# A change to a kernel

A Trainium2 kernel in raw Bass. Each change is traced through the code before it is run; then its result is given, and at the end why.

## The inputs

From the reference program:

~~~python
kernel_name = 'mk_seq_preln_d1_jaxref_r4_938cf9'
~~~

The reference program's inputs, by name, type and shape:

~~~text
L0_attn_hidden_states: float32 [8, 512, 512]
L0_attn_wq_a: float32 [384, 512]
L0_attn_q_norm_w: float32 [384]
L0_attn_wq_b: float32 [3072, 384]
L0_attn_wkv_a: float32 [192, 512]
L0_attn_kv_norm_w: float32 [128]
L0_attn_wkv_b: float32 [4096, 128]
L0_attn_wo: float32 [512, 2048]
L0_ffn_gate_w: float32 [512, 1536]
L0_ffn_up_w: float32 [512, 1536]
L0_ffn_down_w: float32 [1536, 512]
L0_ffn_gate_scale: float32 [1536]
L0_ffn_up_scale: float32 [1536]
L0_ffn_down_scale: float32 [512]
~~~

## The kernel

This version passes the check below. Parts that the changes do not touch are left out, as marked.

~~~python
from contextlib import ExitStack
import concourse.bass as bass
import numpy as np
from concourse import mybir
F32 = mybir.dt.float32
F16 = mybir.dt.float16
F8 = mybir.dt.float8e4
I32 = mybir.dt.int32
U16 = mybir.dt.uint16
ALU = mybir.AluOpType
ACT = mybir.ActivationFunctionType
AX_X = mybir.AxisListType.X
P = 128
B, S, H = 8, 512, 512
NH = 16
QL, KL = 384, 128
DN, DR, DV = 128, 64, 128
DQK = DN + DR
FF = 1536
NT = S // P
NK = H // P
NQ = QL // P
NF = FF // P
HR = DR // 2
EPS_LN = 1e-5
EPS_RMS = 1e-6
XS = 2.0**6
WS = 2.0**8
QS = 2.0**6
KS = 2.0**6
SQ = 2.0**6
VS = 2.0**8
CS = 2.0**-7
FS = 2.0**4
PBOOST = 2.0**4
EXP_SCALE = float(1.0 / np.sqrt(DQK) / (SQ * KS))
LN_BOOST = float(np.log(PBOOST))
PROJ = 1.0 / (XS * WS)
QDOWN = SQ / (QS * WS)
NA = QL + KL + DR
FC = FF // 2
NC_FF = 3 * NK * FF // FC
assert NC_FF == 2 * (NH - 4)
RSQRT_MAGIC = 0x5F3759DF
RSQRT_OPS = 12
def build(nc, x, w_a, w_pe, w_nope, w_k, w_v, w_o, norm_cols, kv_norm_row, w_ffn,
          gate_scale, up_scale, down_scale, ident_d, cos_d, sin_d, out):
    ctx = ExitStack()
    with ctx:
        def sb(name, shape, dt):
            return ctx.enter_context(nc.sbuf_tensor(name, shape, dt))
        def sem(name):
            return ctx.enter_context(nc.semaphore(name))
        WA = sb("WA", [P, 2, NK, QL + KL + DR], F16)
        WAB = sb("WAB", [P, 2, NH, QL], F16)
        WPE = sb("WPE", [P, 2, NQ, NH * DR], F16)
        WVO = sb("WVO", [P, 2, NH, H], F16)
        WFF = sb("WFF", [P, 3 * NK * FF], F16)
        WG = WFF[:, 0:NK * FF].rearrange("p (k f) -> p k f", k=NK)
        WU = WFF[:, NK * FF:2 * NK * FF].rearrange("p (k f) -> p k f", k=NK)
        WD = WFF[:, 2 * NK * FF:3 * NK * FF].rearrange("p (k f) -> p k f", k=NF)
# ... lines 62 to 77 left out
        esum = sb("esum", [P, 2, NT], F32)
        dsum = sb("dsum", [P, NT], F32)
        rden = sb("rden", [P, NT], F32)
        ARENA_B = 108544
        arena = sb("arena", [P, ARENA_B // 4], F32)
        def carve(at, dt, *shape):
            size = {F32: 4, F16: 2, F8: 1, U16: 2}[dt]
            n = int(np.prod(shape))
            assert at % 4 == 0 and n * size % 4 == 0 and at + n * size <= ARENA_B, (at, shape)
            v = arena[:, at // 4:(at + n * size) // 4]
            if dt is not F32:
                v = v.bitcast(dt)
            if len(shape) == 1:
                return v
            names = "abcde"[:len(shape)]
            return v.rearrange(f"p ({' '.join(names)}) -> p {' '.join(names)}",
                               **{c: s for c, s in zip(names, shape)})
        at = [0]
        def take(nbytes):
            a = at[0]
            at[0] += nbytes
            return a
        o_pbuf = take(24576)
        P32 = carve(o_pbuf, F32, NT, S)
        PH = carve(o_pbuf + 8192, F16, 2, NT, S)
        PL = carve(o_pbuf + 16384, F16, 2, NT, S)
        ROT = carve(o_pbuf, F32, 2, S)
        TRG = carve(o_pbuf + 8192, F32, 2, 2, S)
        TH = carve(o_pbuf, F32, 2, S)
        GT = carve(o_pbuf + 4096, F32, 2, S)
        YT = carve(o_pbuf + 4096, F32, 2, H)
        FT = carve(o_pbuf + 8192, F32, 2, S)
        FU = carve(o_pbuf + 12288, F16, 4, 2, S)
        DSC = carve(o_pbuf + 20480, F32, H)
        o_misc = take(6144)
        CT = carve(o_misc + 4096, F16, 2, S)
        QN = carve(o_misc, F32, NT, QL)
        o_q = take(8192)
        QA = carve(o_q, F16, 2, 2, S)
        Q1 = carve(o_q + 4096, F16, 2, S)
        KRAW = carve(o_q, F32, NT, KL + DR)
        KN, KPE = KRAW[:, :, 0:KL], KRAW[:, :, KL:KL + DR]
        KR = carve(o_q + 3072, F32, NT, DR)
        KTR = carve(o_q + 4096, F32, 4, NT * HR)
        KPN = carve(o_q + 6144, F16, NT, 2 * DR)
        KPL = carve(o_q + 7168, F16, NT, 2 * DR)
        KT = carve(take(2048), F16, 2, S)
        KV = carve(take(2048), F16, 2, NT, KL)
        KA = carve(take(1024), F16, S)
        KB = carve(take(1024), F16, S)
        QT = carve(take(6144), F16, 2, NQ, S)
        o_qpe = take(16384)
        QPE = carve(o_qpe, F16, NH, NT, 2 * DR)
        JUNK = QPE.rearrange("p h t d -> p (h t d)")[:, 0:QL]
        o_xt, o_xr, o_xn = take(8192), take(8192), take(8192)
        PT = carve(take(16384), F16, 2, 2, NT, NT, P)
        XT = carve(o_xt, F16, 2, NK, S)
        XR = carve(o_xr, F32, NT, H)
        XN = carve(o_xn, F32, NT, H)
# ... lines 137 to 152 left out
        bank = [ctx.enter_context(nc.psum_tensor(f"bank{i}", [P, 512], F32)) for i in range(4, 8)]
        SC = ctx.enter_context(nc.psum_tensor("scores", [P, 4, 512], F32))
        BQ, BC, BO, BT = bank
        OBANK = (BO, BT, BC, BO)
        KBANK = (BQ, BT, BC, BO)
        def any_bank(n):
            return SC[:, n, :] if n < 4 else bank[n - 4][:, :]
        s = {n: sem(n) for n in (
# ... lines 161 to 167 left out
            "lat", "qap", "qah", "qal", "mxr", "shift",
            "sp", "ex", "ph", "pl", "den", "rden", "ctp", "cth", "ctl", "outp", "outr",
            "gu", "th", "gt", "ft", "fh", "fl", "dn", "yt", "yo",
        )}
# ... lines 172 to 178 left out
            def __init__(self, eng, name, base):
                self.eng, self.sem, self.base, self.n = eng, s[name], base, 0
            def add(self, ins):
                self.n += 1
                ins.then_inc(self.sem, 1)
            def wait(self):
                self.eng.wait_ge(self.sem, self.base + self.n)
            def link(self, ins):
                self.add(ins)
                self.wait()
        def tile(t):
            return slice(t * P, (t + 1) * P)
        def mul3(pe, dst, ls, rs, first, last):
            pe.matmul(dst, lhsT=ls(0), rhs=rs(0), start=first, stop=False)
            pe.matmul(dst, lhsT=ls(0), rhs=rs(1), start=False, stop=False)
            return pe.matmul(dst, lhsT=ls(1), rhs=rs(0), start=False, stop=last)
        block = ctx.enter_context(nc.Block())
        N_A, N_PE, N_AB, N_VO = NK, NQ, NH // 4 * NQ, NH
        SETUP_N = N_A + N_PE + N_AB + N_VO
        def ab_step(m):
            hq, j = m // NQ, m % NQ
            src = SC[:, 1 + m % 3, :].rearrange("p (h n) -> p h n", h=4)
            return hq, j, src, lambda p: WAB[:, p, 4 * hq:4 * hq + 4, tile(j)], ncol[:, j:j + 1]
        def vo_step(h):
            return (BC, BO)[h % 2][:, :], lambda p: WVO[:, p, h, :], ncol[:, NQ:NQ + 1]
        @block.sync
        def _(sp):
# ... lines 206 to 228 left out
            def rope_rows(i, par):
                if isinstance(i, int):
                    src = QPE[:, i].rearrange("p t d -> p (t d)")
                else:
                    src = QPE.rearrange("p h t d -> p (h t d)")[:, bass.ds(i * (NT * 2 * DR), NT * 2 * DR)]
                sp.sem_inc(s["turn"])
                sp.dma_start_transpose(Q1[:, par, :].rearrange("p (t q) -> p t q", t=NT), src).then_inc(q1_t[par], 16)
# ... lines 236 to 248 left out
            def head(i, base, par, ahead=True):
                g = base + i
                if ahead:
                    sp.wait_ge(s["sp"], NT * g + NT)
                    rope_rows(i + 2, par)
                prob_rows(g, par)
            def weight_chunks(cc):
                for k in range(2):
                    sp.wait_ge(s["f_a"], cc * 2 + (k - 1))
                    sp.wait_ge(s["f_b"], cc * 2 + (k - 1))
                    sp.dma_start(f_ring[k], w_ffn[:, bass.ds(cc * (2 * FC) + k * FC, FC)]).then_inc(f_ld[k], 16)
            def pair_step(base, pair, first, final):
                head(pair * 2, base, 0)
                if first:
                    weight_chunks(pair * 2 - 1)
                head(pair * 2 + 1, base, 1)
                if first and not final:
                    weight_chunks(pair * 2)
            def batch(b, last, first=False):
# ... lines 268 to 285 left out
                head(NH - 1, base, 1, ahead=False)
                sp.wait_ge(s["ctp"], (b + 1) * NH)
                sp.dma_start(DSC, down_scale.rearrange("(a d) -> a d", a=1).broadcast_to((P, H))).then_inc(s["ld_dsc"], 16)
                ob = out.rearrange("b (t p) d -> b p t d", p=P)
# ... lines 290 to 302 left out
        def _(pe):
# ... lines 304 to 316 left out
            def output_weights(h):
                if h == 0:
                    pe.wait_ge(s["kb"], 1)
                elif h == 1:
                    pe.wait_ge(s["ktl"], 1)
                else:
                    pe.wait_ge(s["w_lo"], N_A + N_PE + N_AB + h - 1)
                if h % 4 == 0:
                    pe.wait_ge(ld_o[h // 4], 16)
                pe.matmul((BC, BO)[h % 2][:, :], lhsT=g_v[:, h, :], rhs=g_o[:, h, :],
                          start=True, stop=True).then_inc(s["w_psum"], 1)
            def x_transposes(u, tiles=range(NT)):
                for t in tiles:
                    pe.wait_ge(s["xn"], u * NT + t + 1)
                    for k in range(NK):
                        m = pe.transpose(SC[:, t, tile(k)], XN[:, t, tile(k)], ident[:])
                    m.then_inc(s["xtp"], 1)
            def query_latents(u, t):
                pe.wait_ge(s["xth"], u * NT + t + 1)
                pe.wait_ge(s["xtl"], u * NT + t + 1)
                for k in range(NK):
                    m = mul3(pe, SC[:, t, 0:QL], lambda p: XT[:, p, k, tile(t)], lambda p: WA[:, p, k, 0:QL],
                             k == 0, k == NK - 1)
                m.then_inc(s["qkv"], 1)
            def key_latents(t):
                for k in range(NK):
                    m = mul3(pe, KBANK[t][:, 0:KL + DR], lambda p: XT[:, p, k, tile(t)], lambda p: WA[:, p, k, QL:NA],
                             k == 0, k == NK - 1)
                m.then_inc(s["qkv"], 1)
            def latents(u, t):
                query_latents(u, t)
                key_latents(t)
            def q_transposes(a, t):
                pe.wait_ge(s["qn"], a * NT + t + 1)
                for j in range(NQ):
                    m = pe.transpose(bank[t][:, tile(j)], QN[:, t, tile(j)], ident[:])
                m.then_inc(s["qtp"], 1)
            def keys_and_rotated(a, after, with_weights=False):
# ... lines 355 to 361 left out
                for t in range(NT):
                    pe.transpose(BT[:, 64 * t:64 * t + 64].bitcast(F16), KPN[:, t, :], ident16[:])
                    m = pe.transpose(BC[:, 64 * t:64 * t + 64].bitcast(F16), KPL[:, t, :], ident16[:])
                m.then_inc(s["kpp"], 1)
                for half in range(2):
                    for t in range(NT):
                        if half == 0 and after is not None:
                            pe.wait_ge(s["yt"], after + t + 1)
                        if half:
# ... lines 371 to 380 left out
            def absorb(h, g):
                if not (isinstance(h, int) and h == 0):
                    pe.wait_ge(s["qal"], g)
                if isinstance(h, int):
                    w = lambda p, j: WAB[:, p, h, tile(j)]
                else:
                    w = lambda p, j: WAB[:, p, :, :].rearrange("p h n -> p (h n)")[:, bass.ds(h * QL + j * P, P)]
                for j in range(NQ):
                    m = mul3(pe, BQ[:, :], lambda p: w(p, j), lambda p: QT[:, p, j, :], j == 0, j == NQ - 1)
                m.then_inc(s["qap"], 1)
# ... lines 391 to 405 left out
            def values(b, pair, par):
                g = b * NH + pair * 2 + par
                if not (isinstance(g, int) and g == 0):
                    pe.wait_ge(s["outr"], g * NT)
                pe.wait_ge(p_t[par], (b * (NH // 2) + pair + 1) * 64)
                for j in range(NT):
                    pe.matmul(BC[:, :], lhsT=KV[:, 0, j, :], rhs=PT[:, par, 0, :, j, :], start=(j == 0), stop=False)
                    pe.matmul(BC[:, :], lhsT=KV[:, 1, j, :], rhs=PT[:, par, 0, :, j, :], start=False, stop=False)
                    m = pe.matmul(BC[:, :], lhsT=KV[:, 0, j, :], rhs=PT[:, par, 1, :, j, :], start=False,
                                  stop=(j == NT - 1))
                m.then_inc(s["ctp"], 1)
            def project_out(b, pair, par):
                g, h = b * NH + pair * 2 + par, pair * 2 + par
                pe.wait_ge(s["cth"], g + 1)
                pe.wait_ge(s["ctl"], g + 1)
                if isinstance(h, int):
                    w = lambda p: WVO[:, p, h, :]
                else:
                    w = lambda p: WVO[:, p, :, :].rearrange("p h n -> p (h n)")[:, bass.ds(h * H, H)]
                for t in range(NT):
                    if t == 3:
                        pe.wait_ge(s["outr"], g * NT + 1)
                    mul3(pe, OBANK[t][:, :], lambda p: CT[:, p, tile(t)], w, True, True).then_inc(s["outp"], 1)
            def before(pair, par):
                return (pair, 0) if par else (pair - 1, 1)
            def head_step(b, pair, par, first=False, ahead=True):
                scores(b, pair, par)
                if not first:
                    values(b, *before(pair, par))
                if ahead:
                    absorb(pair * 2 + par + 2, b * NH + pair * 2 + par + 2)
                if not first:
                    project_out(b, *before(pair, par))
# ... lines 439 to 476 left out
            def ffn(b, u, last):
                pe.wait_ge(s["xth"], u * NT + NT - 1)
                pe.wait_ge(s["xtl"], u * NT + NT - 1)
                def first_gate_up():
                    for c0, c1 in ((0, 3 * P), (3 * P, S)):
                        if c0:
                            pe.wait_ge(s["xth"], u * NT + NT)
                            pe.wait_ge(s["xtl"], u * NT + NT)
                        for w, dst in ((WG, BQ), (WU, BC)):
                            for k in range(NK):
                                for p in range(2):
                                    m = pe.matmul(dst[:, c0:c1], lhsT=w[:, k, 0:P], rhs=XT[:, p, k, c0:c1],
                                                  start=(k == 0 and p == 0), stop=(k == NK - 1 and p == 1))
                    m.then_inc(s["gu"], 1)
                def gate_up(c, par):
                    n = b * NF + c
                    if not (isinstance(c, int) and c < 2):
                        pe.wait_ge(s["ft"], n - 1)
                    for w, dst in ((WG, bank[2 * par]), (WU, bank[2 * par + 1])):
                        wf = w.rearrange("p k f -> p (k f)")
                        for k in range(NK):
                            for p in range(2):
                                if isinstance(c, int):
                                    lhs = wf[:, k * FF + c * P:k * FF + (c + 1) * P]
                                else:
                                    lhs = wf[:, bass.ds(c * P + k * FF, P)]
                                m = pe.matmul(dst[:, :], lhsT=lhs, rhs=XT[:, p, k, :],
                                              start=(k == 0 and p == 0), stop=(k == NK - 1 and p == 1))
                    m.then_inc(s["gu"], 1)
                def down(c, slot, first, final):
                    n = b * NF + c
                    pe.wait_ge(s["fh"], n + 1)
                    pe.wait_ge(s["fl"], n + 1)
                    for t in range(NT):
                        wd = WD[:, c, :] if isinstance(c, int) else \
                            WD.rearrange("p k f -> p (k f)")[:, bass.ds(c * H, H)]
                        for p in range(2):
                            m = pe.matmul(SC[:, t, :], lhsT=FU[:, slot, p, tile(t)], rhs=wd,
                                          start=(first and p == 0), stop=(final and p == 1))
                        if final:
                            m.then_inc(s["dn"], 1)
                    if not final:
                        m.then_inc(s["dn"], 1)
                first_gate_up()
                for c in range(1, 4):
                    gate_up(c, c % 2)
                    if c >= 2:
                        down(c - 2, c - 2, c == 2, False)
                with pe.Fori(1, NF // 4) as quad:
                    c = quad * 4
                    for k in range(4):
                        gate_up(c + k, k % 2)
                        down(c + (k - 2), (k - 2) % 4, False, False)
                for half in range(2):
                    if not last:
                        pe.wait_ge(s["ft"], b * NF + NF - 1 + half)
                        q_transposes(b + 1, 2 * half)
                        q_transposes(b + 1, 2 * half + 1)
                    down(NF - 2 + half, (NF - 2 + half) % 4, False, half == 1)
            def batch(b, last, first=False):
                attention(b, last, first)
                if last:
                    pe.wait_ge(s["ph"], (b + 1) * NH * NT)
                    x_transposes(2 * b + 1)
                if first:
                    pe.wait_ge(s["f_free"], NC_FF + 2)
                ffn(b, 2 * b + 1 if last else 2 * b + 2, last)
                if not last:
                    keys_and_rotated(b + 1, b * NT)
            pe.wait_ge(s["ld_id"], 16)
            x_transposes(0)
            pe.wait_ge(s["w_lo"], N_A)
            latents(0, 0)
            pe.wait_ge(s["k_scaled"], 1)
            for m in range(N_AB):
                absorbed_weights(m)
            for t in range(1, NT):
                pe.wait_ge(s["w_lo"], N_A + N_PE + N_AB - 3 + t)
                latents(0, t)
            pe.wait_ge(s["lat"], 2 * NT)
            for t in range(NT):
                q_transposes(0, t)
            pe.wait_ge(s["c_id16"], 1)
            pe.wait_ge(s["ld_v"], 16)
            keys_and_rotated(0, None, with_weights=True)
            batch(0, False, first=True)
            with pe.Fori(1, B - 1) as b:
                batch(b, False)
            batch(B - 1, True)
        @block.scalar
        def _(act):
            def absorbed_hi(m):
                act.wait_ge(s["w_psum"], m + 1)
                _, _, src, dst, scale = ab_step(m)
                act.activation(dst(0), src, ACT.Copy, scale=scale).then_inc(s["w_hi"], 1)
            def output_hi(h):
                act.wait_ge(s["w_psum"], N_AB + h + 1)
                src, dst, scale = vo_step(h)
                act.activation(dst(0), src, ACT.Copy, scale=scale).then_inc(s["w_hi"], 1)
            def round_chunk(pair, k):
                c = pair * 4 + (k - 4)
                act.wait_ge(f_ld[k % 2], pair * 32 + (16 * (k // 2) - 16))
                act.wait_ge(s["f_free"], c + 2)
                act.wait_ge(s["f_a"], c + 1)
                act.copy(tick[:, 2 + k % 2:3 + k % 2], ncol[:, 0:1])
                act.activation(f_b8[k % 2], f_ring[k % 2], ACT.Copy, scale=0.5, saturate=False).then_inc(s["f_b"], 1)
                act.activation(f_a16, f_a8[k % 2], ACT.Copy).then_inc(s["f_aw"], 1)
                act.wait_ge(s["f_b"], c + 1)
                act.copy(tick[:, 4 + k % 2:5 + k % 2], ncol[:, 0:1])
                act.activation(f_b16[k % 2], f_b8[k % 2], ACT.Copy, scale=2.0).then_inc(s["f_bw"], 1)
            def x_hi(u, tiles=range(NT)):
                for t in tiles:
                    act.wait_ge(s["xtp"], u * NT + t + 1)
                    act.activation(XT[:, 0, :, tile(t)], SC[:, t, :].rearrange("p (k n) -> p k n", k=NK), ACT.Copy,
                                   scale=XS).then_inc(s["xth"], 1)
            def query_latents(a, t):
                act.wait_ge(s["qkv"], a * (2 * NT) + (2 * t + 1))
                if t > 0:
                    act.wait_ge(s["ssq"], a * (2 * NT) + 2 * t)
                act.activation(JUNK, SC[:, t, 0:QL], ACT.Square, scale=float(PROJ / np.sqrt(QL)),
                               accum_out=ss[:, t, 0:1]).then_inc(s["ssq"], 1)
                act.activation(QN[:, t, :], SC[:, t, 0:QL], ACT.Copy).then_inc(s["lat"], 1)
            def key_latents(a, t):
                act.wait_ge(s["qkv"], a * (2 * NT) + (2 * t + 2))
                act.wait_ge(s["ssq"], a * (2 * NT) + (2 * t + 1))
                act.activation(JUNK[:, 0:KL], KBANK[t][:, 0:KL], ACT.Square, scale=float(PROJ / np.sqrt(KL)),
                               accum_out=ss[:, t, 1:2]).then_inc(s["ssq"], 1)
                act.activation(KRAW[:, t, :], KBANK[t][:, 0:KL + DR], ACT.Copy).then_inc(s["lat"], 1)
            def latents(a, t):
                query_latents(a, t)
                key_latents(a, t)
            def keys_hi(a):
                act.wait_ge(s["kn"], a + 1)
                act.activation(KV[:, 0], KN, ACT.Copy, scale=KS).then_inc(s["kvh"], 1)
                act.wait_ge(s["kr"], a + 1)
                for half in range(2):
                    act.activation(KPN[:, :, half * DR:(half + 1) * DR], KR, ACT.Copy).then_inc(s["kph"], 1)
            def q_hi(a):
                for t in range(NT):
                    act.wait_ge(s["qtp"], a * NT + t + 1)
                    act.activation(QT[:, 0, :, tile(t)], bank[t][:, 0:QL].rearrange("p (k n) -> p k n", k=NQ), ACT.Copy,
                                   scale=QS).then_inc(s["qth"], 1)
            def keys_and_rotated(a, with_weights=False):
                act.wait_ge(s["ktp"], a + 1)
                act.activation(KT[:, 0, :], BO[:, :], ACT.Copy, scale=KS).then_inc(s["kth"], 1)
                act.wait_ge(s["kpp"], a + 1)
                act.activation(KA, BT[:, 0:256].bitcast(F16), ACT.Copy).then_inc(s["ka"], 1)
                for n in range(2 * NT):
                    half, t = n // NT, n % NT
                    if with_weights:
                        output_hi(2 * n)
                        output_hi(2 * n + 1)
                    act.wait_ge(s["rot"], a * 4 * NT + 2 * n + 2)
                    act.activation(QPE[:, half * 8:half * 8 + 8, t, DR * (t % 2):DR * (t % 2) + DR],
                                   ROT[:, n % 2].rearrange("p (h d) -> p h d", h=NH // 2), ACT.Copy).then_inc(s["qpeh"], 1)
                    if n == NT - 1:
                        qa_hi(a * NH, 0)
            def qa_hi(g, par):
                act.wait_ge(s["qap"], g + 1)
                act.activation(QA[:, par, 0, :], BQ[:, :], ACT.Copy, scale=QDOWN).then_inc(s["qah"], 1)
            def probs(g, par, first):
                for t in range(NT):
                    act.wait_ge(s["shift"], NT * g + t + 1)
                    if not first and t % 2 == 0:
                        act.wait_ge(s["pl"], 2 * g - 1 + t // 2)
                    act.activation(P32[:, t, :], SC[:, t, :], ACT.Exp, scale=EXP_SCALE, bias=shift[:, t:t + 1],
                                   accum_out=esum[:, par, t:t + 1]).then_inc(s["ex"], 1)
                    act.activation(PH[:, par, t, :], SC[:, t, :], ACT.Exp, scale=EXP_SCALE,
                                   bias=shift[:, t:t + 1]).then_inc(s["ph"], 1)
            def context_hi(g):
                act.wait_ge(s["ctp"], g + 1)
                act.activation(CT[:, 0, :], BC[:, :], ACT.Copy, scale=CS).then_inc(s["cth"], 1)
            def head_step(i, base, par, first=False, ahead=True, chunks=None):
                g = base + i
                probs(g, par, first)
                if not first:
                    context_hi(g - 1)
                if chunks is not None:
                    round_chunk(chunks, 2 * par)
                if ahead:
                    qa_hi(g + 2, par)
                if chunks is not None:
                    round_chunk(chunks, 2 * par + 1)
            def attention(b, first):
                base = b * NH
                qa_hi(base + 1, 1)
                head_step(0, base, 0, first=True)
                head_step(1, base, 1)
                with act.Fori(1, NH // 2 - 1) as pair:
                    i = pair * 2
                    chunks = pair if first else None
                    head_step(i, base, 0, chunks=chunks)
                    head_step(i + 1, base, 1, chunks=chunks)
                head_step(NH - 2, base, 0, ahead=False)
                head_step(NH - 1, base, 1, ahead=False)
            def ffn(b, last):
                def tile_step(c, par, slot):
                    n = b * NF + c
                    act.wait_ge(s["gu"], n + 1)
                    scale = gsc[:, c:c + 1] if isinstance(c, int) else gsc[:, bass.ds(c, 1)]
                    act.activation(TH[:, par, :], bank[2 * par][:, :], ACT.Tanh, scale=scale).then_inc(s["th"], 1)
                    act.wait_ge(s["ft"], n + 1)
                    if not (isinstance(c, int) and c < 4):
                        act.wait_ge(s["dn"], b * (NF - 1 + NT) + c - 3)
                    act.activation(FU[:, slot, 0, :], FT[:, par, :], ACT.Copy).then_inc(s["fh"], 1)
                for c in range(4):
                    tile_step(c, c % 2, c)
                    if c == 2 and not last:
                        keys_hi(b + 1)
                with act.Fori(1, NF // 4) as quad:
                    c = quad * 4
                    for k in range(4):
                        tile_step(c + k, k % 2, k)
            def batch(b, last, first=False):
                attention(b, first)
                if not last:
                    x_hi(2 * b + 1)
                    latents(b + 1, 0)
                context_hi(b * NH + NH - 1)
                if not last:
                    for t in range(1, NT - 1):
                        latents(b + 1, t)
                    query_latents(b + 1, 3)
                    x_hi(2 * b + 2, (0, 1, 2))
                    key_latents(b + 1, 3)
                    x_hi(2 * b + 2, (3,))
                else:
                    x_hi(2 * b + 1)
                ffn(b, last)
                if not last:
                    q_hi(b + 1)
                    keys_and_rotated(b + 1)
            act.wait_ge(s["ld_a"], 16)
            for k in range(N_A):
                act.activation(WA[:, 0, k, :], g_a[:, k, :], ACT.Copy, scale=WS).then_inc(s["w_hi"], 1)
            x_hi(0)
            act.wait_ge(s["ld_pe"], 16)
            act.wait_ge(s["c_cols"], 4)
            for j in range(N_PE):
                act.activation(WPE[:, 0, j, :], g_pe[:, j, :], ACT.Copy,
                               scale=ncol[:, j:j + 1]).then_inc(s["w_hi"], 1)
            latents(0, 0)
            for m in range(N_AB):
                absorbed_hi(m)
            for t in range(1, NT):
                latents(0, t)
            keys_hi(0)
            q_hi(0)
            keys_and_rotated(0, with_weights=True)
            batch(0, False, first=True)
            with act.Fori(1, B - 1) as b:
                batch(b, False)
            batch(B - 1, True)
        @block.vector
        def _(dve):
            def split_lo(dst, src, scale, hi):
                return dve.scalar_tensor_tensor(out=dst, in0=src, scalar=scale, in1=hi, op0=ALU.mult, op1=ALU.subtract)
            def weights_lo(n, src, dst, scale):
                dve.wait_ge(s["w_hi"], n + 1)
                split_lo(dst(1), src, scale, dst(0)).then_inc(s["w_lo"], 1)
            def round_chunk(pair, k):
                dve.wait_ge(f_ld[k % 2], pair * 32 + (16 * (k // 2) - 16))
                dve.memset(tick[:, k % 2:k % 2 + 1], 0.0)
                dve.tensor_scalar(f_a8[k % 2], f_ring[k % 2], 240.0, -240.0, ALU.min, ALU.max,
                                  saturate=False).then_inc(s["f_a"], 1)
            def join_chunk(pair, k):
                c = pair * 4 + (k - 4)
                dve.wait_ge(s["f_bw"], c + 1)
                dve.wait_ge(s["f_free"], c + 2)
                dve.tensor_scalar(f_clip, f_b16[k % 2], 240.0, -240.0, ALU.min, ALU.max).then_inc(s["f_clip"], 1)
                dve.wait_ge(s["f_clip"], c + 1)
                dve.tensor_tensor(f_clip, f_b16[k % 2], f_clip, ALU.subtract).then_inc(s["f_diff"], 1)
                dve.wait_ge(s["f_diff"], c + 1)
                dve.wait_ge(s["f_aw"], c + 1)
                dve.tensor_tensor(WFF[:, bass.ds(c * FC, FC)], f_a16, f_clip, ALU.add).then_inc(s["f_free"], 1)
            def rsqrt(ch, v, n, eps):
                ve, y, t = rs_v[:, 0:n], rs_y[:, 0:n], rs_t[:, 0:n]
                if len(v.shape) == 3:
                    ve, y, t = (q.rearrange("p (a b) -> p a b", a=v.shape[1]) for q in (ve, y, t))
                ch.link(dve.tensor_scalar(ve, v, eps, None, ALU.add))
                ve, y, t = rs_v[:, 0:n], rs_y[:, 0:n], rs_t[:, 0:n]
                ch.link(dve.tensor_scalar(t.bitcast(I32), ve.bitcast(I32), 1, None, ALU.logical_shift_right))
                ch.link(dve.tensor_scalar(y.bitcast(I32), t.bitcast(I32), -1.0, float(RSQRT_MAGIC), ALU.mult, ALU.add))
                for _ in range(3):
                    ch.link(dve.tensor_tensor(t, y, y, ALU.mult))
                    ch.link(dve.scalar_tensor_tensor(out=t, in0=t, scalar=-0.5, in1=ve, op0=ALU.mult, op1=ALU.mult))
                    ch.link(dve.scalar_tensor_tensor(out=y, in0=t, scalar=1.5, in1=y, op0=ALU.add, op1=ALU.mult))
            LN_N = 9 + RSQRT_OPS
            def layer_stats(src, u):
                ch = Chain(dve, "ln_chain", u * LN_N)
                for t in range(NT):
                    if isinstance(u, int) and u == 0:
                        dve.wait_ge(ld_x0[t], 16)
                    ch.add(dve.bn_stats(bn[:, t, :], src[:, t, :]))
                ch.wait()
                ch.add(dve.memset(rs_t[:, 0:NT], 0.0))
                for t in range(NT):
                    ch.add(dve.bn_aggr(mv[:, t, :], bn[:, t, :]))
                ch.wait()
                rsqrt(ch, mv[:, :, 1], NT, EPS_LN)
                assert ch.n == LN_N
            def layer_norm(src, u):
                for t in range(NT):
                    dve.tensor_scalar(XN[:, t, :], src[:, t, :], mv[:, t, 0:1], rs_y[:, t:t + 1], ALU.subtract,
                                      ALU.mult).then_inc(s["xn"], 1)
            def x_lo(u):
                for t in range(NT):
                    dve.wait_ge(s["xth"], u * NT + t + 1)
                    split_lo(XT[:, 1, :, tile(t)], SC[:, t, :].rearrange("p (k n) -> p k n", k=NK), XS,
                             XT[:, 0, :, tile(t)]).then_inc(s["xtl"], 1)
            def latents_norm(a):
                dve.wait_ge(s["ssq"], (a + 1) * 2 * NT)
                ch = Chain(dve, "rms_chain", a * RSQRT_OPS)
                rsqrt(ch, ss[:, :, :], 2 * NT, EPS_RMS)
                assert ch.n == RSQRT_OPS
                dve.wait_ge(s["lat"], (a + 1) * 2 * NT)
            def keys_norm(a):
                for t in range(NT):
                    m = dve.tensor_scalar(KN[:, t, :], KN[:, t, :], rs_y[:, 2 * t + 1:2 * t + 2], PROJ, ALU.mult,
                                          ALU.mult)
                m.then_inc(s["kn"], 1)
            def q_norm(a):
                for t in range(NT):
                    dve.tensor_scalar(QN[:, t, :], QN[:, t, :], rs_y[:, 2 * t:2 * t + 1], PROJ, ALU.mult,
                                      ALU.mult).then_inc(s["qn"], 1)
            def keys_rotate(a):
                kc = Chain(dve, "k_chain", a * 5)
                pair = KPE.rearrange("p t (d two) -> p t d two", two=2)
                prod = [KTR[:, n].rearrange("p (t d) -> p t d", t=NT) for n in range(4)]
                for n, (e, tab) in enumerate(((0, cosT), (1, sinT), (0, sinT), (1, cosT))):
                    kc.add(dve.tensor_tensor(prod[n], pair[:, :, :, e], tab[:], ALU.mult))
                kc.wait()
                rk = KR.rearrange("p t (d two) -> p t d two", two=2)
                kc.add(dve.tensor_tensor(rk[:, :, :, 0], prod[0], prod[1], ALU.subtract))
                dve.tensor_tensor(rk[:, :, :, 1], prod[2], prod[3], ALU.add).then_inc(s["kr"], 1)
                kc.wait()
            def keys_lo(a):
                dve.wait_ge(s["kvh"], a + 1)
                split_lo(KV[:, 1], KN, KS, KV[:, 0]).then_inc(s["kvl"], 1)
                dve.wait_ge(s["kph"], a * 2 + 2)
                twice = lambda v: v.unsqueeze(2).broadcast_to((P, NT, 2, DR))
                dve.tensor_tensor(KPL.rearrange("p t (two d) -> p t two d", two=2), twice(KR), twice(KPN[:, :, 0:DR]),
                                  ALU.subtract).then_inc(s["kpl"], 1)
            def q_lo(a):
                for t in range(NT):
                    dve.wait_ge(s["qth"], a * NT + t + 1)
                    split_lo(QT[:, 1, :, tile(t)], bank[t][:, 0:QL].rearrange("p (k n) -> p k n", k=NQ), QS,
                             QT[:, 0, :, tile(t)]).then_inc(s["qtl"], 1)
            def rot_lo(a, n):
                half, t = n // NT, n % NT
                heads = slice(half * 8, half * 8 + 8)
                dve.wait_ge(s["qpeh"], a * 2 * NT + n + 1)
                hi, lo = (slice(DR * o, DR * o + DR) for o in (t % 2, 1 - t % 2))
                dve.tensor_tensor(QPE[:, heads, t, lo], ROT[:, n % 2].rearrange("p (h d) -> p h d", h=NH // 2),
                                  QPE[:, heads, t, hi], ALU.subtract).then_inc(s["qpel"], 1)
            def keys_and_rotated(a, with_weights=False):
                dve.wait_ge(s["kth"], a + 1)
                split_lo(KT[:, 1, :], BO[:, :], KS, KT[:, 0, :]).then_inc(s["ktl"], 1)
                dve.wait_ge(s["kpp"], a + 1)
                dve.tensor_copy(KB, BC[:, 0:256].bitcast(F16)).then_inc(s["kb"], 1)
                for n in range(2 * NT):
                    t = n % NT
                    dve.wait_ge(s["qpp"], a * 2 * NT + n + 1)
                    if n >= 2:
                        dve.wait_ge(s["rot"], a * 4 * NT + 2 * n - 2)
                    pair = SC[:, t, :].rearrange("p (h d two) -> p h d two", d=HR, two=2)
                    for m, tab in enumerate((cosT, sinT)):
                        r = dve.tensor_tensor(
                            TRG[:, n % 2, m].rearrange("p (h d two) -> p h d two", d=HR, two=2), pair,
                            tab[:, t, :].unsqueeze(1).unsqueeze(3).broadcast_to((P, NH // 2, HR, 2)), ALU.mult)
                    r.then_inc(s["rot4"], 1)
                    if n >= 1:
                        rot_lo(a, n - 1)
                    if with_weights:
                        for h in (2 * n, 2 * n + 1):
                            weights_lo(N_A + N_PE + N_AB + h, *vo_step(h))
                    if n == NT:
                        qa_lo(a * NH, 0)
                rot_lo(a, 2 * NT - 1)
            def qa_lo(g, par):
                dve.wait_ge(s["qah"], g + 1)
                split_lo(QA[:, par, 1, :], BQ[:, :], QDOWN, QA[:, par, 0, :]).then_inc(s["qal"], 1)
            def maxima(g):
                for t in range(NT):
                    dve.wait_ge(s["sp"], NT * g + t + 1)
                    dve.tensor_reduce(mx[:, t:t + 1], SC[:, t, :], AX_X, ALU.max).then_inc(s["mxr"], 1)
                    dve.wait_ge(s["mxr"], NT * g + t + 1)
                    dve.tensor_scalar(shift[:, t:t + 1], mx[:, t:t + 1], -EXP_SCALE, LN_BOOST, ALU.mult,
                                      ALU.add).then_inc(s["shift"], 1)
            def out_of_head(g, par):
                dve.tensor_scalar(dsum[:], esum[:, par, :], KS * VS * CS, None, ALU.mult).then_inc(s["den"], 1)
                dve.wait_ge(s["den"], g + 1)
                dve.reciprocal(rden[:], dsum[:]).then_inc(s["rden"], 1)
                dve.wait_ge(s["cth"], g + 1)
                split_lo(CT[:, 1, :], BC[:, :], CS, CT[:, 0, :]).then_inc(s["ctl"], 1)
            def add_out(g, t):
                if t == 0:
                    dve.wait_ge(s["rden"], g + 1)
                dve.wait_ge(s["outp"], g * NT + t + 1)
                dve.scalar_tensor_tensor(out=XR[:, t, :], in0=OBANK[t][:, :], scalar=rden[:, t:t + 1],
                                         in1=XR[:, t, :], op0=ALU.mult, op1=ALU.add).then_inc(s["outr"], 1)
            def head_step(i, base, par, first=False, ahead=True, chunks=None):
                g = base + i
                if chunks is not None:
                    round_chunk(chunks, 2 * par)
                    round_chunk(chunks, 2 * par + 1)
                maxima(g)
                if not first:
                    out_of_head(g - 1, 1 - par)
                if chunks is not None:
                    join_chunk(chunks, 2 * par)
                if not first:
                    for t in range(NT):
                        add_out(g - 1, t)
                if ahead:
                    qa_lo(g + 2, par)
                if chunks is not None:
                    join_chunk(chunks, 2 * par + 1)
            def attention(b, last, first):
                base = b * NH
                qa_lo(base + 1, 1)
                head_step(0, base, 0, first=True)
                dve.wait_ge(s["ld_res"], base + 16)
                head_step(1, base, 1)
                with dve.Fori(1, NH // 2 - 1) as pair:
                    i = pair * 2
                    chunks = pair if first else None
                    head_step(i, base, 0, chunks=chunks)
                    head_step(i + 1, base, 1, chunks=chunks)
                if not last and not first:
                    dve.wait_ge(s["ld_x"], b * 16 + 16)
                    layer_stats(XN, 2 * b + 1)
                head_step(NH - 2, base, 0, ahead=False)
                if first:
                    dve.wait_ge(s["ld_x"], 16)
                    layer_stats(XN, 1)
                if not last:
                    layer_norm(XN, 2 * b + 1)
                head_step(NH - 1, base, 1, ahead=False)
                if not last:
                    x_lo(2 * b + 1)
                g = base + NH - 1
                out_of_head(g, 1)
                for t in range(NT):
                    add_out(g, t)
            def ffn(b, last):
                def tile_step(c, par):
                    n = b * NF + c
                    dve.wait_ge(s["th"], n + 1)
                    dve.scalar_tensor_tensor(out=GT[:, par, :], in0=TH[:, par, :], scalar=1.0, in1=bank[2 * par][:, :],
                                             op0=ALU.add, op1=ALU.mult).then_inc(s["gt"], 1)
                    dve.wait_ge(s["gt"], n + 1)
                    if not (isinstance(c, int) and c < 2):
                        dve.wait_ge(s["fl"], n - 1)
                    scale = usc[:, c:c + 1] if isinstance(c, int) else usc[:, bass.ds(c, 1)]
                    dve.scalar_tensor_tensor(out=FT[:, par, :], in0=bank[2 * par + 1][:, :], scalar=scale,
                                             in1=GT[:, par, :], op0=ALU.mult, op1=ALU.mult).then_inc(s["ft"], 1)
                for c in range(4):
                    if c == 0 and not last:
                        latents_norm(b + 1)
                        keys_norm(b + 1)
                    if c == 1 and not last:
                        keys_rotate(b + 1)
                    tile_step(c, c % 2)
                    if c == 2 and not last:
                        q_norm(b + 1)
                    if c == 3 and not last:
                        keys_lo(b + 1)
                with dve.Fori(1, NF // 4) as quad:
                    c = quad * 4
                    for k in range(4):
                        tile_step(c + k, k % 2)
                if not last:
                    q_lo(b + 1)
                dve.wait_ge(s["ld_dsc"], b * 16 + 16)
                for t in range(NT):
                    dve.wait_ge(s["dn"], b * (NF - 1 + NT) + NF - 1 + t + 1)
                    if t >= 2:
                        dve.wait_ge(s["yo"], b * NT + t - 1)
                    dve.scalar_tensor_tensor(out=YT[:, t % 2], in0=SC[:, t, :], scalar=1.0 / FS, in1=DSC, op0=ALU.mult,
                                             op1=ALU.mult).then_inc(s["yt"], 1)
            def batch(b, last, first=False):
                attention(b, last, first)
                u = 2 * b + 1 if last else 2 * b + 2
                dve.wait_ge(s["outr"], (b + 1) * NH * NT)
                layer_stats(XR, u)
                dve.wait_ge(s["xtp"], u * NT)
                layer_norm(XR, u)
                x_lo(u)
                ffn(b, last)
                if not last:
                    keys_and_rotated(b + 1)
            layer_stats(XN, 0)
            layer_norm(XN, 0)
            for k in range(N_A):
                weights_lo(k, g_a[:, k, :], lambda p, k=k: WA[:, p, k, :], WS)
            x_lo(0)
            dve.wait_ge(s["ld_id"], 16)
            dve.tensor_copy(ident16[:], ident[:]).then_inc(s["c_id16"], 1)
            dve.memset(tick[:, 0:2], 0.0).then_inc(s["f_free"], 2)
            dve.wait_ge(s["ld_const"], 16 * 5)
            cc = Chain(dve, "c_cols", 0)
            cc.add(dve.tensor_scalar(ncol[:, 0:NQ], ncol[:, 0:NQ], WS, None, ALU.mult))
            cc.add(dve.tensor_scalar(ncol[:, NQ:NQ + 1], ncol[:, NQ:NQ + 1], VS, None, ALU.mult))
            cc.add(dve.scalar_tensor_tensor(out=usc[:], in0=usc[:], scalar=FS / (2 * XS * XS), in1=gsc[:],
                                            op0=ALU.mult, op1=ALU.mult))
            cc.wait()
            cc.link(dve.tensor_scalar(gsc[:], gsc[:], 0.5 / XS, None, ALU.mult))
            for j in range(N_PE):
                weights_lo(N_A + j, g_pe[:, j, :], lambda p, j=j: WPE[:, p, j, :], ncol[:, j:j + 1])
            for m in range(N_AB):
                weights_lo(N_A + N_PE + m, *ab_step(m)[2:])
            latents_norm(0)
            q_norm(0)
            keys_norm(0)
            keys_rotate(0)
            keys_lo(0)
            q_lo(0)
            keys_and_rotated(0, with_weights=True)
            batch(0, False, first=True)
            with dve.Fori(1, B - 1) as b:
                batch(b, False)
            batch(B - 1, True)
        @block.gpsimd
        def _(pool):
            def rotate(a):
                for n in range(2 * NT):
                    pool.wait_ge(s["rot4"], a * 2 * NT + n + 1)
                    if n >= 2:
                        pool.wait_ge(s["qpel"], a * 2 * NT + n - 1)
                    rq = ROT[:, n % 2].rearrange("p (n two) -> p n two", two=2)
                    by_cos, by_sin = (TRG[:, n % 2, m].rearrange("p (n two) -> p n two", two=2) for m in range(2))
                    pool.tensor_tensor(rq[:, :, 0], by_cos[:, :, 0], by_sin[:, :, 1], ALU.subtract).then_inc(s["rot"], 1)
                    pool.tensor_tensor(rq[:, :, 1], by_sin[:, :, 0], by_cos[:, :, 1], ALU.add).then_inc(s["rot"], 1)
            def head(g, par):
                for half in range(2):
                    two = slice(2 * half, 2 * half + 2)
                    pool.wait_ge(s["ex"], NT * g + 2 * half + 2)
                    pool.wait_ge(s["ph"], NT * g + 2 * half + 2)
                    pool.tensor_tensor(PL[:, par, two, :], P32[:, two, :], PH[:, par, two, :],
                                       ALU.subtract).then_inc(s["pl"], 1)
            def attention(b):
                base = b * NH
                with pool.Fori(0, NH // 2) as pair:
                    i = pair * 2
                    head(base + i, 0)
                    head(base + i + 1, 1)
            def ffn(b):
                def tile_step(c, par, slot):
                    n = b * NF + c
                    pool.wait_ge(s["fh"], n + 1)
                    pool.tensor_tensor(FU[:, slot, 1, :], FT[:, par, :], FU[:, slot, 0, :],
                                       ALU.subtract).then_inc(s["fl"], 1)
                for c in range(4):
# ... lines 1031 to 1038 left out
            def batch(b, last):
                attention(b)
                ffn(b)
                if not last:
                    rotate(b + 1)
            pool.wait_ge(s["ld_k"], 32)
            pool.tensor_tensor(g_k, g_k, g_kn.unsqueeze(1).broadcast_to((P, NH, KL)), ALU.mult).then_inc(s["k_scaled"], 1)
            rotate(0)
            batch(0, False)
# ... lines 1048 to 1050 left out
def _tables():
    inv = 1.0 / 10000.0 ** (np.arange(0, DR, 2, dtype=np.float32) / DR)
    f = np.outer(np.arange(S, dtype=np.float32), inv)
    return {
        "ident": np.eye(P, dtype=np.float32),
        "cos": (np.cos(f) * np.float32(QDOWN)).astype(np.float32),
        "sin": (np.sin(f) * np.float32(QDOWN)).astype(np.float32),
    }
def kernel(**inputs):
# ... lines 1060 to 1063 left out
    def add(name, a):
        a = np.ascontiguousarray(a)
        arrays[name] = a
        args.append(nc.dram_tensor(name, a.shape, mybir.dt.from_np(a.dtype), kind="ExternalInput").ap())
    def rows(a):
        return a.reshape(-1, P, a.shape[-1]).transpose(1, 0, 2)
# ... lines 1070 to 1087 left out
    args.append(nc.dram_tensor("out", (B, S, H), F32, kind="ExternalOutput").ap())
# ... lines 1089 to 1092 left out
~~~

## The check

Each version is built for the chip and then run in the instruction-level simulator with its race detector on. The run must end, and the outputs must be finite and agree with the reference within bounds. A version can fail by a data race, a semaphore race, a deadlock, NaN or inf, wrong values, a read of memory that it has not written, or a refusal by the build. The simulator fills memory that was never written with NaN and refuses most reads of bytes that still belong to an earlier tile.

## Change 1, to the kernel above

~~~diff
--- before.py
+++ after.py
@@ -643,14 +643,9 @@
                                    accum_out=esum[:, par, t:t + 1]).then_inc(s["ex"], 1)
                     act.activation(PH[:, par, t, :], SC[:, t, :], ACT.Exp, scale=EXP_SCALE,
                                    bias=shift[:, t:t + 1]).then_inc(s["ph"], 1)
-            def context_hi(g):
-                act.wait_ge(s["ctp"], g + 1)
-                act.activation(CT[:, 0, :], BC[:, :], ACT.Copy, scale=CS).then_inc(s["cth"], 1)
             def head_step(i, base, par, first=False, ahead=True, chunks=None):
                 g = base + i
                 probs(g, par, first)
-                if not first:
-                    context_hi(g - 1)
                 if chunks is not None:
                     round_chunk(chunks, 2 * par)
                 if ahead:
@@ -692,7 +687,6 @@
                 if not last:
                     x_hi(2 * b + 1)
                     latents(b + 1, 0)
-                context_hi(b * NH + NH - 1)
                 if not last:
                     for t in range(1, NT - 1):
                         latents(b + 1, t)
@@ -867,6 +861,8 @@
                 dve.tensor_scalar(dsum[:], esum[:, par, :], KS * VS * CS, None, ALU.mult).then_inc(s["den"], 1)
                 dve.wait_ge(s["den"], g + 1)
                 dve.reciprocal(rden[:], dsum[:]).then_inc(s["rden"], 1)
+                dve.wait_ge(s["ctp"], g + 1)
+                dve.tensor_scalar(CT[:, 0, :], BC[:, :], CS, None, ALU.mult).then_inc(s["cth"], 1)
                 dve.wait_ge(s["cth"], g + 1)
                 split_lo(CT[:, 1, :], BC[:, :], CS, CT[:, 0, :]).then_inc(s["ctl"], 1)
             def add_out(g, t):
~~~

### Trace

1. Hunks, in order.
 - `context_hi` on the scalar queue goes: wait on `ctp`, read BC, write `CT[:, 0, :]`, increment `cth`.
 - Its call after `probs(g, ...)` in `head_step` goes.
 - Its call for head 15 goes, between `latents(b + 1, 0)` and the t=1,2 latents (before `x_hi` in the last batch).
 - `out_of_head` on the vector queue gains `wait_ge(s["ctp"], g + 1)` and a `tensor_scalar` BC→`CT[:, 0, :]` by CS, incrementing `cth`.

2. Operand legality and values. BC is a single fp32 PSUM input, CT is fp16 in SBUF, and the scalar is an immediate. The Trainium skill allows VectorE PSUM reads with at most one PSUM tensor input. Both forms compute fp32 times 2^-7 and round to fp16. Legal, with the same arithmetic.

3. Does the new vector instruction race with its neighbour? `split_lo` reads `CT[:, 0, :]` just written. The skill warns that VectorE program order alone does not protect a read-after-write; here `dve.wait_ge(s["cth"], g + 1)` stands between. `cth` rises once per head: heads 0, 1, 15 of batch 0 reach 1, 2, 16; the last head reaches 128. `out_of_head` is called for g-1 in every head_step but the first, then for g=15. One incrementing engine, one count per head; no semaphore ambiguity.

4. Is BC complete and held? `values` ends with `m.then_inc(s["ctp"], 1)`, so `ctp>=g+1` means BC holds head g. The next BC writer is `project_out` t=2, behind `cth` and `ctl`; `ctl` follows both vector reads. The following `values(g+1)` waits `outr >= (g+1)*4`. No matmul meets the new read, and the old scalar read of the same bank is gone.

5. WAR on CT: could hi of head g overwrite what `project_out(g-1)` reads? `values(g)` waits for `outr=g*4`, hence all four `outp` of g-1, hence its matmuls are finished. `ctp` carries that to the vector engine.

6. What did the removed scalar wait protect? `probs(g)` overwrites `PH[par]`, last used by head g-2 and read by its transposing DMA. Formerly `context_hi(g-2)` waited `ctp=g-1` in step g-1. Now step g-1 on the vector queue waits the same count in `out_of_head(g-2)`, and `maxima(g)` follows it; probs(g) waits `shift >= 4g+t+1`. For g=2: `ctp>=1` is met before shift 9. `values(0)` waited `p_t[0]`, so the DMA has finished. The same path puts the dsum read of esum before its rewrite. P32 is covered by `pl`.

7. Head 15 and the arena. QN occupies 0..6144 of o_misc in 1536-byte tiles; CT is 4096..6144. Thus QN tile 2 (3072..4608) and tile 3 (4608..6144) overlap CT, and scalar order no longer puts the hi write before these copies. They wait `qkv`. PE's order at the batch end is in omitted attention lines. CT must already be read by `project_out` before QN replaces it, a requirement the old scalar wait on `ctp` did not provide. Whatever orders those reads also orders the vector hi write, because `project_out` waits `cth`. Next batch, q_transposes read QN before the `values` whose `ctp` admits a new CT write.

8. Did old `cth` for head 15 also tell PE that scalar `latents(b+1, 0)` had finished? Yes: it came later in that queue. Banks involved are SC[0] and BQ. BQ is next written by first_gate_up behind `xth >= u*NT+3`, which follows those reads in the scalar FIFO. SC[0] is rewritten by x_transposes(2b+2); its visible wait is only `xn`. Tiles 1 and 2 were never covered by `cth`, so a `lat`-type wait is needed for them; whether it also names tile 0 is in omitted lines. No printed fault follows.

9. Could the move cycle? Vector formerly waited `cth`, itself behind `ctp`; it now waits `ctp` directly. The scalar queue loses a wait. Its round_chunk still waits `f_ld`, `f_free`, `f_a`, `f_b`, and the vector `round_chunk` precedes maxima. `f_free` joins retain their order. No added edge.

10. Weighing: the riskiest new access is the vector write of `CT[:, 0, :]`, closed by `ctp` before and `cth` after it. The lost scalar wait is replaced through `shift`. SC[0] at the batch end is the remaining uncertainty. The forecast is a pass.

Verdict before the run: it passes the check (chance of passing: 84 in 100).

### Result

The version failed with a data race.

~~~text
RaceCondition: Single-core race (core 0)
READ(esum) without proper synchronization with prior op WRITE(esum) which is Activation instruction #1792, but this READ is only synchronized with Activation instructions through #1791.
Prior Instruction I-6127 : ACT Activation wait:S[pl]>=253 out=[dt.float32@arena_set:[[27136, 128], [1, 512]], dt.float32@esum_set+4:[[8, 128], [1, 1]]] in=[dt.float32@scores_set:[[2048, 128], [1, 512]], dt.float32@shift_set:[[4, 128], [1, 1]], 0.000017619331945484187, 0] func=ActivationFunctionType.Exp  update:S[ex]++1
Current Instruction I-8178 : DVE TensorScalarPtr out=[dt.float32@dsum_set:[[4, 128], [1, 4]]] in=[dt.float32@esum_set+4:[[8, 128], [1, 4]], 128] op0=AluOpType.mult reverse0=False op1=AluOpType.bypass reverse1=False apply_transpose=False is_tensor_scalar_addr=False is_scalar_tensor_tensor=False is_tensor_tensor_scan=False negate_second_output=False  update:S[den]++1
~~~

## Trying a fix

The writer is ScalarE's first `Exp` of head 127: `2 * g - 1 + t // 2 = 253` gives g=127, t=0, and `esum_set+4` is parity 1, tile 0. The reader is the `dsum` instruction of the final `out_of_head(g, 1)`, ordered only through #1791. Formerly `out_of_head(126)` waited for `cth` 127, incremented by `context_hi(126)` after `probs(127)` in the scalar queue, so it also published `esum`. Removing that call from scalar `head_step` set off the fault: `ctp` 127 can arrive before head 127's exponentials. Other batches retain `x_lo(2 * b + 1)`, whose `xth` follows `probs`; the last batch has no such wait. Earlier heads are likely ordered by the left-out `scores` lines. The final call needs all four `ex` increments first; waiting there adds nothing to the head loop.

~~~diff
--- before.py
+++ after.py
@@ -913,4 +913,5 @@
                     x_lo(2 * b + 1)
                 g = base + NH - 1
+                dve.wait_ge(s["ex"], NT * g + NT)
                 out_of_head(g, 1)
                 for t in range(NT):
~~~

`ex` rises four times per head, so the last wait needs 4*127+4 = 512, the completion of all `esum` writes of head 127. `maxima(127)` has already supplied the shifts, and `probs(127)` needs nothing from the final `out_of_head`, so no cycle appears. Other batches get a wait already met behind `xth`. The remaining risk is a later access in the last batch that leaned on the old scalar order; `ctp`, `gu` and `ph` appear to cover those. Chance of passing: 90 in 100.

The patched version passed the check.

The pass confirms that the `ex` wait before the final call cures the race the check reported; the patched version was not run on a chip. Seven other batches pass the same wait, already met behind `xth`. Nothing of the change is given up. The pass shows that earlier heads are ordered, but the account of how rests on a guess at left-out `scores` lines; the wait could also stand first in `out_of_head`, naming the producer for every head.

## Why change 1 failed

The deciding rule, from the Trainium skill's page on the architecture, is that engines run independently and meet only through semaphores, so a cross-engine read needs a chain of semaphore waits, direct or through other engines, that starts at a count raised by the write or by work ordered after it. Before the change, strict FIFO on the scalar queue made `cth` the start of such a chain for the preceding `probs` as well as for CT. A chip could read stale or partial sums; the timing is not run.

The trace in hindsight. The forecast was wrong, and step 6 is where it went wrong. It asked what the removed wait protected, but not what the removed increment told its waiters. Of `esum` it says only "The same path puts the dsum read of esum before its rewrite". That is the write-after-read direction. The read after the write was assumed.

Step 8 did ask what the old `cth` said about earlier scalar work, but only for PE and `latents(b+1, 0)`, not for the vector engine and `probs`.

The printed code showed it. After `maxima(127)`, `out_of_head(126, 0)` waits `den`, `ctp` and a `cth` that the vector engine now raises itself, and `add_out(126, t)` waits `rden` and `outp`. None of these waits names a scalar count from `probs(127)`, and the report, which orders the read only through #1791, shows that none reaches one indirectly.

Step 3 followed `out_of_head` up to count 128 but looked only at the CT pair. The patched version adds nothing for the overlap and banks of steps 7 and 8. Step 10 called SC[0] the remaining uncertainty, which was false: the `esum` read after the last head's Exps was open too, and it was the one that failed.

To carry over. When an instruction that increments a semaphore moves to another engine, list every wait on that semaphore and ask which earlier work of the old engine's queue it also vouched for, including the last batch, which is written outside the loop and skips other waits.
